# A change to a kernel

A Trainium2 kernel in raw Bass. Each change is traced through the code before it is run; then its result is given, and at the end why.

## The inputs

From the reference program:

~~~python
kernel_name = 'mk_decoder_preln_d1_seqx_r8_06e241'
~~~

The reference program's inputs, by name, type and shape:

~~~text
x: float32 [32, 64, 256]
ctx_1024: float32 [32, 64, 128]
L0_attn_Wq: float32 [256, 2048]
L0_attn_Wk: float32 [256, 2048]
L0_attn_Wv: float32 [256, 2048]
L0_attn_Ww: float32 [256, 2048]
L0_attn_cq: float32 [2048, 4]
L0_attn_ck: float32 [2048, 4]
L0_attn_cv: float32 [2048, 4]
L0_attn_Wf1: float32 [256, 128]
L0_attn_Wf2: float32 [128, 2048]
L0_attn_Wb: float32 [256, 16]
L0_attn_Wg1: float32 [256, 128]
L0_attn_Wg2: float32 [128, 2048]
L0_attn_bg2: float32 [2048]
L0_attn_norm_w: float32 [128]
L0_attn_Wo: float32 [2048, 256]
L0_xattn_Wq: float32 [256, 2048]
L0_xattn_Wk: float32 [128, 2048]
L0_xattn_Wv: float32 [128, 2048]
L0_xattn_Wo: float32 [2048, 256]
L0_xattn_gq: float32 [128]
L0_xattn_gk: float32 [128]
L0_ffn_gate_w: float32 [8, 256]
L0_ffn_expert_w: float32 [8, 256, 256]
L0_ffn_expert_b: float32 [8, 256]
~~~

## The kernel

This version passes the check below. Parts that the changes do not touch are left out, as marked.

~~~python
from contextlib import ExitStack, contextmanager
import numpy as np
import concourse.bass as bass
from concourse import mybir
F32 = mybir.dt.float32
BF16 = mybir.dt.bfloat16
ALU = mybir.AluOpType
ACT = mybir.ActivationFunctionType
AX = mybir.AxisListType
P = 128
B, T, HID = 32, 64, 256
TOKENS = B * T
CDIM = 128
H = 16
KH = HID // P
PAIRS = TOKENS // P
G = 512
NP = G // P
NS = G // T
GROUPS = TOKENS // G
UNITS = GROUPS * H
TAPS = 4
# ... lines 23 to 39 left out
    after = same & (s % T >= mid) & (s <= t)
    before = same & (s % T < mid) & (s > t)
# ... lines 42 to 46 left out
def stage_semaphores(nc):
    with ExitStack() as ctx:
# ... lines 49 to 53 left out
        with nc.Block() as block:
            @block.sync
            def _(sp):
                for s in used:
                    sp.sem_clear(s)
def layernorm_block(nc, sems, tag, x_all, xT_all, ident, load=None):
    with ExitStack() as ctx:
        def sb(name, shape, dt=F32):
            return ctx.enter_context(nc.sbuf_tensor(f"{tag}_{name}", shape, dt))
# ... lines 63 to 82 left out
        def _(sp):
            if load is not None:
                for dst, src in load:
                    sp.dma_start(dst, src).then_inc(loaded, 16)
        @block.vector
        def _(dve):
            dve.memset(eps[:], EPS).then_inc(eps_set, 1)
            if load is not None:
                dve.wait_ge(loaded, 16 * len(load))
# ... lines 92 to 105 left out
                    last = dve.tensor_scalar(xn[:, g % 2, p, :], x_all[:, q, :], moments[:, q, 0:1],
                                             rstd[:, q:q + 1], ALU.subtract, ALU.mult)
                last.then_inc(xn_done, 1)
        @block.scalar
        def _(act):
            act.wait_ge(eps_set, 1)
            act.wait_ge(moments_done, 1)
            act.activation(std[:], moments[:, :, 1], ACT.Sqrt, bias=eps[:]).then_inc(std_done, 1)
            for g in range(GROUPS):
                act.wait_ge(turned_done, g + 1)
                for k in range(KH):
                    last = act.copy(xT_all[:, k, g * G:(g + 1) * G], turned[g % 2 * KH + k][:])
                last.then_inc(kept, 1)
        @block.tensor
        def _(pe):
            for g in range(GROUPS):
                pe.wait_ge(xn_done, g + 1)
                if g >= 2:
                    pe.wait_ge(kept, g - 1)
                for k in range(KH):
                    for p in range(NP):
                        last = pe.transpose(turned[g % 2 * KH + k][:, p * P:(p + 1) * P],
                                            xn[:, g % 2, p, k * P:(k + 1) * P], ident)
                last.then_inc(turned_done, 1)
def lowrank_block(nc, sems, xT_all, f1T, g1T, beta, Wf1g1, Wb, ident, small):
    with ExitStack() as ctx:
        def sb(name, shape, dt=F32):
            return ctx.enter_context(nc.sbuf_tensor(name, shape, dt))
        def sem(name):
            return sems(name)
        bT = sb("bT", [H, TOKENS])
        banks = [ctx.enter_context(nc.psum_tensor(f"low{k}", [P, G], F32)) for k in range(3)]
        beta_ps = ctx.enter_context(nc.psum_tensor("beta_ps", [P, PAIRS, H], F32))
        low_done = sem("low_done")
        low_kept = sem("low_kept")
        bT_kept = sem("bT_kept")
        beta_turned = sem("beta_turned")
        beta_done = sem("beta_done")
        block = ctx.enter_context(nc.Block())
        @block.tensor
        def _(pe):
            for g in range(GROUPS):
                cols = slice(g * G, (g + 1) * G)
                if g >= 1:
                    pe.wait_ge(low_kept, 2 * g)
                    pe.wait_ge(bT_kept, g)
                for n in range(2):
                    for k in range(KH):
                        last = pe.matmul(banks[n][:], Wf1g1[:, k, n, :], xT_all[:, k, cols],
                                         start=(k == 0), stop=(k == KH - 1))
                for k in range(KH):
                    last = pe.matmul(banks[2][0:H, :], Wb[:, k, :], xT_all[:, k, cols],
                                     start=(k == 0), stop=(k == KH - 1))
                last.then_inc(low_done, 1)
            pe.wait_ge(bT_kept, GROUPS)
            for q in range(PAIRS):
                last = pe.transpose(beta_ps[:, q, :], bT[:, q * P:(q + 1) * P], ident[0:H, 0:H])
            last.then_inc(beta_turned, 1)
        @block.scalar
        def _(act):
            for g in range(GROUPS):
                cols = slice(g * G, (g + 1) * G)
                act.wait_ge(low_done, g + 1)
                act.activation(bT[:, cols], banks[2][0:H, :], ACT.Sigmoid).then_inc(bT_kept, 1)
                act.copy(f1T[:, cols], banks[0][:]).then_inc(low_kept, 1)
        @block.vector
        def _(dve):
            for g in range(GROUPS):
                dve.wait_ge(low_done, g + 1)
                dve.tensor_copy(g1T[:, g * G:(g + 1) * G], banks[1][:]).then_inc(low_kept, 1)
            dve.wait_ge(beta_turned, 1)
            dve.tensor_copy(beta.rearrange("p g h q -> p g q h"),
                            beta_ps[:].rearrange("p (g q) h -> p g q h", g=GROUPS)).then_inc(beta_done, 1)
def gsa_block(nc, sems, w_heads, x_all, xT_all, f1T, g1T, beta, Wo, consts):
    ident, span, causal = consts
    with ExitStack() as ctx:
        def sb(name, shape, dt=F32):
            return ctx.enter_context(nc.sbuf_tensor(name, shape, dt))
        def psum(name, shape, dt=F32):
            return ctx.enter_context(nc.psum_tensor(name, shape, dt))
# ... lines 186 to 192 stand in the diff
        expD = sb("expD", [P, G])
        expDneg = sb("expDneg", [P, G])
        gate = [sb(f"gate{i}", [P, G]) for i in range(2)]
        w2 = sb("w2", [P, G])
        wdec = [sb(f"wdec{i}", [P, G]) for i in range(2)]
        wdec_tok = sb("wdec_tok", [P, G])
        v_tok = [sb(f"v_tok{i}", [P, G]) for i in range(2)]
        qk = sb("qk", [P, G])
        score = sb("score", [P, G])
        probs = sb("probs", [P, G])
        pdec = sb("pdec", [P, G])
        pdec_chan = sb("pdec_chan", [P, G])
        mix = sb("mix", [P, G])
        osq = sb("osq", [P, G])
        o_tok = sb("o_tok", [P, G])
        o_chan = sb("o_chan", [P, G])
        ones = sb("ones", [P, P])
        half = sb("half", [P, 1])
        l2eps = sb("l2eps", [P, 1])
        zeros = sb("zeros", [P, G], BF16)
        hbias = sb("hbias", [P, 1])
        lnw = sb("lnw", [P, NP])
        rw = sb("rw", [P, NP])
        coef = [sb(f"coef{i}", [P, NP]) for i in range(2)]
        smax = sb("smax", [P, NP])
        nmax = sb("nmax", [P, NP])
        Z = sb("Z", [P, NP])
        Zeps = [sb(f"Zeps{i}", [P, NP]) for i in range(2)]
        ssq = sb("ssq", [P, NP])
        y = sb("y", [P, NP])
        lny = sb("lny", [P, NP])
        rho = sb("rho", [P, NP])
        bank0, bank1, bank2, bank3, bank4, bank5 = (psum(f"bank{n}", [P, G]) for n in range(6))
        outacc = [psum(f"outacc{n}", [P, 2, HID]) for n in range(2)]
        primed = {
            "tensor": "xq xk xv xw gx gate_x dtok dchan wsq att wdecT vT scores pdecT pv o oT wo",
            "scalar": "tapq tapk tapv tapw gabs gexp gln decay ndecay gate_th siluq siluk siluv siluw lnw_s rw_s "
                      "wdec_tok_s v_tok_s exps pdec_chan_s osq_s lny_s rho_s",
            "vector": "convq convk convv convw glog_s coef_s qk_s score_s smax_s nmax_s Zeps_s y_s mix_s "
                      "o_tok_s o_chan_s",
            "gpsimd": "w2_s wdec_s f1_s hbias_s pdec_s",
        }
        S = {n: sem(n) for names in primed.values() for n in names.split()}
        weights_in = [sem(f"weights_in{i}") for i in range(2)]
        consts_set = sem("consts_set")
        group_out = sem("group_out")
        block = ctx.enter_context(nc.Block())
        CONV = TAPS - 1
        def prime(eng, who):
            for n in primed[who].split():
                eng.sem_inc(S[n], 1)
        def done(n, times=1):
            return times * (n + 1) + 1
        def before(n, times=1):
            return times * n + 1
        def two_before(n):
            return n
        def run_units(eng, front, merged, group_start=None, group_end=None):
            front(0, 0)
            merged(-1, None, 1, outputs=False)
            with eng.Fori(0, GROUPS) as g:
                if group_start is not None:
                    group_start(g)
                with eng.Fori(0, H // 2) as j:
                    for par in range(2):
                        merged(g * H + j * 2 + par, j * 2 + par, par)
                if group_end is not None:
                    group_end(g)
        def pairs(t):
            return t[:].rearrange("p (q c) -> p q c", q=NP)
        def pc(t, p):
            return t[:, p * P:(p + 1) * P]
        @block.sync
        def _(sp):
            def load(n, h, par):
                sp.dma_start(hw[par][:], w_heads[h]).then_inc(weights_in[par], 16)
            load(0, 0, 0)
            load(1, 1, 1)
            with sp.Fori(0, UNITS // 2) as m:
                for par in range(2):
                    n = 2 * m + par
                    sp.wait_ge(S["gate_x"], done(n))
                    sp.wait_ge(S["hbias_s"], done(n))
                    sp.wait_ge(S["convw"], done(n, CONV))
                    load(n + 2, (n + 2) % H, par)
        @block.gpsimd
        def _(pool):
            prime(pool, "gpsimd")
            pool.memset(ones[:], 1.0).then_inc(consts_set, 1)
            pool.memset(half[:], 0.5).then_inc(consts_set, 1)
            pool.memset(l2eps[:], L2EPS).then_inc(consts_set, 1)
            pool.memset(zeros[:], 0.0).then_inc(consts_set, 1)
            pool.wait_ge(consts_set, 4)
            def front(n, par):
                pool.wait_ge(S["gx"], before(n))
                pool.tensor_copy(f1[:], f1T[:, bass.ts(n // H, G)]).then_inc(S["f1_s"], 1)
                pool.wait_ge(weights_in[par], 16 * (n // 2 + 1))
                pool.wait_ge(S["gate_th"], before(n))
                pool.tensor_tensor(hbias[:], hw[par][:, W_BIAS:W_BIAS + 1], half[:], ALU.mult)\
                    .then_inc(S["hbias_s"], 1)
            def merged(b, h, par, outputs=True):
                a, apar, n = b + 1, 1 - par, b + 2
                pool.wait_ge(S["siluw"], done(a))
                pool.wait_ge(S["wsq"], before(a))
                pool.tensor_tensor(w2[:], w[:], w[:], ALU.mult).then_inc(S["w2_s"], 1)
                pool.wait_ge(S["ndecay"], done(a))
                if outputs:
                    pool.wait_ge(S["pv"], two_before(a))
                pool.tensor_tensor(wdec[apar][:], w[:], expDneg[:], ALU.mult).then_inc(S["wdec_s"], 1)
                front(n, par)
                pool.wait_ge(S["exps"], done(a, NP))
                pool.wait_ge(S["pdecT"], before(a))
                pool.tensor_tensor(pdec[:], probs[:], expD[:], ALU.mult).then_inc(S["pdec_s"], 1)
            run_units(pool, front, merged)
        @block.tensor
        def _(pe):
            prime(pe, "tensor")
            pe.wait_ge(consts_set, 4)
            def project(n, par, bank, w_col, step):
                cols = bass.ts(n // H, G)
                for kk in range(KH):
                    last = pe.matmul(bank[:], hw[par][:, w_col + kk * P:w_col + (kk + 1) * P], xT_all[:, kk, cols],
                                     start=(kk == 0), stop=(kk == KH - 1))
                last.then_inc(S[step], 1)
            def f_q(n, par):
                pe.wait_ge(weights_in[par], 16 * (n // 2 + 1))
                pe.wait_ge(S["convv"], before(n, CONV))
                project(n, par, bank0, W_Q, "xq")
            def f_k(n, par):
                pe.wait_ge(S["convw"], before(n, CONV))
                project(n, par, bank1, W_K, "xk")
            def f_v(n, par):
                pe.wait_ge(S["convq"], done(n, CONV))
                project(n, par, bank0, W_V, "xv")
            def f_w(n, par):
                pe.wait_ge(S["convk"], done(n, CONV))
                project(n, par, bank1, W_W, "xw")
            def f_decay_logits(n, par):
                pe.wait_ge(S["f1_s"], done(n))
                pe.wait_ge(S["v_tok_s"], before(n))
                for p in range(NP):
                    last = pe.matmul(pc(bank5, p), pc(f1, p), hw[par][:, W_F2:W_F2 + P], start=True, stop=True)
                last.then_inc(S["gx"], 1)
            def f_decays(n, par):
                pe.wait_ge(S["glog_s"], done(n))
                for p in range(NP):
                    last = pe.matmul(pc(bank5, p), pc(glog, p), span, start=True, stop=True)
                last.then_inc(S["dchan"], 1)
                pe.wait_ge(S["score_s"], before(n))
                pe.matmul(bank2[:], span, glog[:], start=True, stop=True).then_inc(S["dtok"], 1)
            def f_gate(n, par, outputs=True):
                if outputs:
                    pe.wait_ge(S["o_tok_s"], two_before(n))
                cols = bass.ts(n // H, G)
                if not outputs:
                    pe.wait_ge(S["gate_th"], before(n))
                pe.matmul(bank4[:], hw[par][:, W_G2:W_G2 + P], g1T[:, cols], start=True, stop=True)\
                    .then_inc(S["gate_x"], 1)
            def front(n, par):
                f_q(n, par)
                f_k(n, par)
# ... lines 354 to 359 stand in the diff
                a, apar, n = b + 1, 1 - par, b + 2
                pe.wait_ge(S["siluk"], done(a))
# ... lines 362 to 368 stand in the diff
                    pe.wait_ge(S["o_chan_s"], before(b))
# ... lines 370 to 376 stand in the diff
                    last = pe.matmul(pc(bank5, p), pc(w2, p), ones[:], start=True, stop=True)
                last.then_inc(S["wsq"], 1)
                if outputs:
                    pe.wait_ge(S["pdec_chan_s"], done(b))
                    for s0 in range(0, G, T):
                        rows, p0 = s0 % P, s0 // P * P
                        t_halves = pdec_chan[:, p0:p0 + P].rearrange("m (u v t) -> m v u t", u=2, v=2)
                        o_halves = bank3[:, p0:p0 + P].rearrange("m (u v t) -> m v u t", u=2, v=2)
                        pe.matmul(o_halves[rows:rows + T, 1], wdec[par][:, s0:s0 + T], t_halves[:, 1],
                                  start=True, stop=True)
                        last = pe.matmul(o_halves[rows:rows + T // 2, 0], wdec[par][:, s0:s0 + T // 2],
                                         t_halves[:, 0], start=True, stop=True)
                    last.then_inc(S["pv"], 1)
                pe.wait_ge(S["wdec_s"], done(a))
                pe.wait_ge(S["lnw_s"], done(a))
                for p in range(NP):
                    last = pe.transpose(pc(bank5, p), pc(wdec[apar], p), ident)
                last.then_inc(S["wdecT"], 1)
                f_k(n, par)
                pe.wait_ge(S["qk_s"], done(a))
                pe.wait_ge(S["wdec_tok_s"], done(a))
                for p in range(NP):
                    last = pe.matmul(pc(bank2, p), pc(qk, p), pc(wdec_tok, p), start=True, stop=True)
                last.then_inc(S["scores"], 1)
                if outputs:
                    pe.wait_ge(S["mix_s"], done(b))
                    pe.wait_ge(S["gate_th"], done(a))
                    for p in range(NP):
                        last = pe.matmul(pc(bank4, p), pc(mix, p), pc(v_tok[par], p), start=True, stop=True)
                    last.then_inc(S["o"], 1)
                pe.wait_ge(S["siluv"], done(a))
                for p in range(NP):
                    last = pe.transpose(pc(bank5, p), pc(v, p), ident)
                last.then_inc(S["vT"], 1)
# ... lines 411 to 422 stand in the diff
                    for p in range(NP):
                        last = pe.matmul(outacc[p // 2][:, p % 2, :], pc(o_chan, p), Wo[:, bass.ts(h, HID)],
                                         start=False, stop=False, skip_group_check=True)
                    last.then_inc(S["wo"], 1)
            def group_start(g):
                pe.wait_ge(group_out, g + 1)
                for n in range(2):
                    pe.matmul(outacc[n][:].rearrange("p a c -> p (a c)"), zeros[:, 0:P], zeros[:],
                              start=True, stop=False, skip_group_check=True)
            run_units(pe, front, merged, group_start=group_start)
        @block.scalar
        def _(act):
            prime(act, "scalar")
            act.wait_ge(consts_set, 4)
            def tap(n, par, bank, dst, col, x_step, conv_step, free_waits):
                act.wait_ge(S[x_step], done(n))
                for s in free_waits:
                    act.wait_ge(S[s], before(n))
# ... lines 441 to 448 stand in the diff
                tap(n, par, bank0, v, 2, "xv", "tapv", ["vT"])
            def f_tapw(n, par):
                tap(n, par, bank1, w, 3, "xw", "tapw", ["w2_s", "wdec_s"])
            def f_log_sigmoid(n, par):
                act.wait_ge(S["gx"], done(n))
                act.wait_ge(S["glog_s"], before(n))
                act.activation(gtmp[:], bank5[:], ACT.Abs).then_inc(S["gabs"], 1)
                act.wait_ge(S["gabs"], done(n))
                act.activation(gtmp[:], gtmp[:], ACT.Exp, scale=-1.0).then_inc(S["gexp"], 1)
                act.wait_ge(S["gexp"], done(n))
                act.activation(gtmp[:], gtmp[:], ACT.Ln, bias=1.0).then_inc(S["gln"], 1)
            def f_decays(n, par):
                act.wait_ge(S["dchan"], done(n))
                act.wait_ge(S["wdec_s"], before(n))
                act.activation(expDneg[:], bank5[:], ACT.Exp, scale=-1.0).then_inc(S["ndecay"], 1)
                act.wait_ge(S["dtok"], done(n))
                act.wait_ge(S["pdec_s"], before(n))
# ... lines 466 to 472 stand in the diff
                act.wait_ge(S["gate_x"], done(n))
                act.wait_ge(S["hbias_s"], done(n))
                if outputs:
                    act.wait_ge(S["o_chan_s"], two_before(n))
# ... lines 477 to 487 stand in the diff
                a, apar, n = b + 1, 1 - par, b + 2
                if outputs:
# ... lines 490 to 496 stand in the diff
                act.wait_ge(S["coef_s"], before(a))
                act.activation(rw[:], lnw[:], ACT.Exp, scale=-0.5).then_inc(S["rw_s"], 1)
                act.wait_ge(S["wdecT"], done(a))
                act.wait_ge(S["scores"], before(a))
                act.copy(wdec_tok[:], bank5[:]).then_inc(S["wdec_tok_s"], 1)
                f_tapk(n, par)
                act.wait_ge(S["vT"], done(a))
                if outputs:
                    act.wait_ge(S["o"], two_before(a))
                act.copy(v_tok[apar][:], bank5[:]).then_inc(S["v_tok_s"], 1)
                if outputs:
                    act.wait_ge(S["o"], done(b))
                    act.wait_ge(S["y_s"], before(b))
                    for p in range(NP):
                        act.activation(pc(osq, p), pc(bank4, p), ACT.Square, accum_out=ssq[:, p:p + 1])\
                            .then_inc(S["osq_s"], 1)
                act.wait_ge(S["nmax_s"], done(a))
                act.wait_ge(S["pdec_s"], before(a))
                act.wait_ge(S["Zeps_s"], before(a))
                for p in range(NP):
                    act.activation(pc(probs, p), pc(score, p), ACT.Exp, bias=nmax[:, p:p + 1], scale=SCALE,
                                   accum_out=Z[:, p:p + 1]).then_inc(S["exps"], 1)
                f_tapv(n, par)
                if outputs:
                    act.wait_ge(S["y_s"], done(b))
                    act.activation(lny[:], y[:], ACT.Ln).then_inc(S["lny_s"], 1)
                    act.wait_ge(S["lny_s"], done(b))
                    act.wait_ge(S["o_tok_s"], before(b))
# ... lines 525 to 530 stand in the diff
        @block.vector
        def _(dve):
            prime(dve, "vector")
            dve.sem_inc(group_out, 1)
            dve.wait_ge(consts_set, 4)
            def conv(n, par, bank, dst, col, tap_step, conv_step):
                x3 = bank[:].rearrange("p (s t) -> p s t", s=NS)
                d3 = dst[:].rearrange("p (s t) -> p s t", s=NS)
                dve.wait_ge(S[tap_step], done(n))
                for shift in range(1, TAPS):
                    if shift > 1:
                        dve.wait_ge(S[conv_step], before(n, CONV) + shift - 1)
                    c = W_CONV + TAPS * col + TAPS - 1 - shift
                    dve.scalar_tensor_tensor(out=d3[:, :, shift:T], in0=x3[:, :, 0:T - shift],
# ... lines 545 to 551 stand in the diff
                conv(n, par, bank0, v, 2, "tapv", "convv")
            def f_convw(n, par):
                conv(n, par, bank1, w, 3, "tapw", "convw")
            def f_glog(n, par):
                dve.wait_ge(S["gln"], done(n))
                dve.wait_ge(S["dchan"], before(n))
                dve.wait_ge(S["dtok"], before(n))
                dve.scalar_tensor_tensor(out=glog[:], in0=bank5[:], scalar=0.0, in1=gtmp[:], op0=ALU.min,
                                         op1=ALU.subtract).then_inc(S["glog_s"], 1)
            def beta_of(i):
                return beta.rearrange("p g h q -> p (g h q)")[:, bass.ts(i, NP)]
            def front(n, par):
                f_convq(n, par)
                f_convk(n, par)
# ... lines 566 to 574 stand in the diff
                    for p in range(NP):
                        last = dve.scalar_tensor_tensor(out=pc(mix, p), in0=pc(bank3, p),
                                                        scalar=coef[par][:, p:p + 1], in1=causal,
                                                        op0=ALU.mult, op1=ALU.mult)
                    last.then_inc(S["mix_s"], 1)
                dve.wait_ge(S["rw_s"], done(a))
                if outputs:
                    dve.wait_ge(S["mix_s"], two_before(a))
                dve.tensor_tensor(coef[apar][:], rw[:], beta_of(a), ALU.mult).then_inc(S["coef_s"], 1)
                dve.wait_ge(S["coef_s"], done(a))
                dve.wait_ge(S["att"], done(a))
                dve.wait_ge(S["scores"], before(a))
                for p in range(NP):
                    last = dve.scalar_tensor_tensor(out=pc(qk, p), in0=pc(bank2, p), scalar=coef[apar][:, p:p + 1],
                                                    in1=causal, op0=ALU.mult, op1=ALU.mult)
                last.then_inc(S["qk_s"], 1)
                f_convk(n, par)
                dve.wait_ge(S["scores"], done(a))
                dve.wait_ge(S["exps"], before(a, NP))
                dve.tensor_tensor(score[:], bank2[:], expD[:], ALU.mult).then_inc(S["score_s"], 1)
                dve.wait_ge(S["score_s"], done(a))
                dve.tensor_reduce(smax[:], pairs(score), AX.X, ALU.max).then_inc(S["smax_s"], 1)
                dve.wait_ge(S["smax_s"], done(a))
                dve.tensor_scalar(nmax[:], smax[:], -SCALE, None, ALU.mult).then_inc(S["nmax_s"], 1)
                if outputs:
                    dve.wait_ge(S["osq_s"], done(b, NP))
                    dve.wait_ge(S["Zeps_s"], done(b))
                    dve.wait_ge(S["lny_s"], before(b))
                    dve.scalar_tensor_tensor(out=y[:], in0=ssq[:], scalar=4.0 / P, in1=Zeps[par][:], op0=ALU.mult,
                                             op1=ALU.add).then_inc(S["y_s"], 1)
                f_convv(n, par)
                dve.wait_ge(S["exps"], done(a, NP))
                if outputs:
                    dve.wait_ge(S["y_s"], two_before(a))
                dve.scalar_tensor_tensor(out=Zeps[apar][:], in0=Z[:], scalar=4.0 * EPS, in1=Z[:], op0=ALU.mult,
                                         op1=ALU.mult).then_inc(S["Zeps_s"], 1)
                if outputs:
                    dve.wait_ge(S["rho_s"], done(b))
                    dve.wait_ge(S["oT"], before(b))
                    for p in range(NP):
                        last = dve.tensor_scalar(pc(o_tok, p), pc(bank4, p), rho[:, p:p + 1], None, ALU.mult)
                    last.then_inc(S["o_tok_s"], 1)
                f_glog(n, par)
                f_convw(n, par)
                if outputs:
                    dve.wait_ge(S["oT"], done(b))
                    dve.wait_ge(S["gate_th"], done(b))
# ... lines 622 to 627 stand in the diff
                    xs = x_all[:, bass.ds(g * NP + 2 * m, 2), :]
                    last = dve.tensor_tensor(xs, xs, outacc[m][:], ALU.add)
                last.then_inc(group_out, 1)
            run_units(dve, front, merged, group_end=group_end)
def context_block(nc, sems, ctx_all, ctxT, gqk, xT_pad, ident, load):
    with ExitStack() as ctx:
        def sem(name):
            return sems(name)
        banks = [ctx.enter_context(nc.psum_tensor(f"ctx_turned{k}", [P, G], F32)) for k in range(2)]
        gq_gk = ctx.enter_context(nc.sbuf_tensor("gq_gk", [P, 2], F32))
        loaded = sem("ctx_loaded")
        turned = sem("ctx_turned")
        kept = sem("ctx_kept")
        gqk_done = sem("gqk_done")
        padded = sem("ctx_padded")
        block = ctx.enter_context(nc.Block())
        @block.sync
        def _(sp):
            for dst, src in load:
                sp.dma_start(gq_gk[:] if dst is None else dst, src).then_inc(loaded, 16)
        @block.gpsimd
        def _(pool):
            pool.memset(ctxT[:, TOKENS:TOKENS + G], 0.0).then_inc(padded, 1)
            pool.memset(xT_pad, 0.0).then_inc(padded, 1)
        @block.tensor
        def _(pe):
            pe.wait_ge(loaded, 16 * len(load))
            for g in range(GROUPS):
                if g >= 2:
                    pe.wait_ge(kept, g - 1)
                for p in range(NP):
                    last = pe.transpose(banks[g % 2][:, p * P:(p + 1) * P], ctx_all[:, g * NP + p, :], ident)
                last.then_inc(turned, 1)
        @block.scalar
        def _(act):
            for g in range(GROUPS):
                act.wait_ge(turned, g + 1)
                act.copy(ctxT[:, g * G:(g + 1) * G], banks[g % 2][:]).then_inc(kept, 1)
        @block.vector
        def _(dve):
            dve.wait_ge(loaded, 16 * len(load))
            dve.tensor_tensor(gqk[:], gq_gk[:, 0:1], gq_gk[:, 1:2], ALU.mult).then_inc(gqk_done, 1)
def cross_block(nc, sems, w_heads, x_all, xT_all, ctxT, gqk, Wo, ident):
    with ExitStack() as ctx:
        def sb(name, shape, dt=F32):
            return ctx.enter_context(nc.sbuf_tensor(f"x_{name}", shape, dt))
        def psum(name, shape, dt=F32):
            return ctx.enter_context(nc.psum_tensor(f"x_{name}", shape, dt))
        def sem(name):
            return sems(f"x_{name}")
        hw = [sb(f"head_weights{i}", [P, X_HEAD]) for i in range(2)]
        ctxg = sb("ctxg", [P, G])
        q = sb("q_chan", [P, G])
        q2 = sb("q2", [P, G])
        ksq = sb("ksq", [P, G])
        k_tok = sb("k_tok", [P, G])
        k = sb("k_chan", [P, G])
        v_tok = sb("v_tok", [P, G])
        score = sb("score", [P, NP, T])
        probs = sb("probs", [P, NP, T])
        wide = sb("wide", [P, NP, P])
        wide_chan = sb("wide_chan", [P, G])
        o_chan = sb("o_chan", [P, G])
        ones = sb("ones", [P, 1])
        eps = sb("eps", [P, 1])
        zeros = sb("zeros", [P, G], BF16)
        ssk = sb("ssk", [P, NP])
        ln2 = sb("ln2", [P, 2, NP])
        rk_rq = sb("rk_rq", [P, 2, NP])
        rq = sb("rq", [P, NP])
        smax = sb("smax", [P, NP])
        Z = sb("Z", [P, NP])
        rZ = sb("rZ", [P, NP])
        bank0, bank1, bank2, bank3, bank4, bank5 = (psum(f"bank{n}", [P, G]) for n in range(6))
        outacc = [psum(f"outacc{n}", [P, 2, HID]) for n in range(2)]
        primed = {
            "tensor": "xq xk xv qss kT scores probsT o wo",
            "scalar": "q_s q2_s ksq_s lnk lnq rkq exps wide_chan_s o_chan_s v_s k_s",
            "vector": "score_s smax_s sub_s Z_s rZ_s wide_s k_tok_s rq_s",
            "gpsimd": "ctxg_s",
        }
        S = {n: sem(n) for names in primed.values() for n in names.split()}
# ... lines 710 to 716 left out
        def done(n, times=1):
            return times * (n + 1) + 1
        def before(n, times=1):
# ... lines 720 to 730 left out
        def pc(t, p):
            return t[:, p * P:(p + 1) * P]
# ... lines 733 to 735 left out
        def _(sp):
            def load(n, h, par):
                sp.dma_start(hw[par][:], w_heads[h]).then_inc(weights_in[par], 16)
            load(0, 0, 0)
            load(1, 1, 1)
            with sp.Fori(0, UNITS // 2 - 1) as m:
                for par in range(2):
                    n = 2 * m + par
                    sp.wait_ge(S["xv"], done(n))
                    load(n + 2, (n + 2) % H, par)
            sp.wait_ge(S["xv"], done(UNITS - 2))
            load(UNITS, 0, 0)
# ... lines 748 to 761 left out
        def _(pe):
            prime(pe, "tensor")
            pe.wait_ge(consts_set, 4)
            def f_q(n, par):
                pe.wait_ge(weights_in[par], 16 * (n // 2 + 1))
                pe.wait_ge(S["lnq"], before(n))
                for kk in range(KH):
                    last = pe.matmul(bank0[:], hw[par][:, X_Q + kk * P:X_Q + (kk + 1) * P],
                                     xT_all[:, kk, bass.ts(n // H, G)], start=(kk == 0), stop=(kk == KH - 1))
                last.then_inc(S["xq"], 1)
            def f_k(n, par):
                pe.wait_ge(S["ctxg_s"], done(n))
                pe.wait_ge(S["k_tok_s"], before(n))
                for p in range(NP):
                    last = pe.matmul(pc(bank1, p), pc(ctxg, p), hw[par][:, X_K:X_K + P], start=True, stop=True)
                last.then_inc(S["xk"], 1)
            def f_v(n, par):
                pe.wait_ge(S["v_s"], before(n))
                for p in range(NP):
                    last = pe.matmul(pc(bank4, p), pc(ctxg, p), hw[par][:, X_V:X_V + P], start=True, stop=True)
                last.then_inc(S["xv"], 1)
            def f_qss(n, par):
                pe.wait_ge(S["q2_s"], done(n))
                pe.wait_ge(S["q_s"], done(n))
                for p in range(NP):
                    last = pe.matmul(bank0[:, p:p + 1], pc(q2, p), ones[:], start=True, stop=True)
                last.then_inc(S["qss"], 1)
            def f_kT(n, par):
                pe.wait_ge(S["k_tok_s"], done(n))
                pe.wait_ge(S["k_s"], before(n))
                for p in range(NP):
                    last = pe.transpose(pc(bank3, p), pc(k_tok, p), ident)
                last.then_inc(S["kT"], 1)
            def front(n, par):
                f_q(n, par)
# ... lines 797 to 800 left out
            def merged(i, h, par):
# ... lines 802 to 805 left out
                for p in range(NP):
                    for half in range(2):
                        at = slice(p * P + half * T, p * P + (half + 1) * T)
                        last = pe.matmul(bank2[half * T:(half + 1) * T, p * T:(p + 1) * T], q[:, at], k[:, at],
                                         start=True, stop=True)
                last.then_inc(S["scores"], 1)
                f_q(n, npar)
# ... lines 813 to 815 left out
                for p in range(NP):
                    last = pe.transpose(pc(bank5, p), wide[:, p, :], ident)
# ... lines 818 to 821 left out
                for p in range(NP):
                    last = pe.matmul(pc(bank2, p), pc(v_tok, p), pc(wide_chan, p), start=True, stop=True)
# ... lines 824 to 826 left out
                for p in range(NP):
                    last = pe.matmul(outacc[p // 2][:, p % 2, :], pc(o_chan, p), Wo[:, bass.ts(h, HID)],
# ... lines 829 to 837 left out
        def _(act):
# ... lines 839 to 841 left out
            def f_q(n, par):
                act.wait_ge(S["xq"], done(n))
                act.wait_ge(S["scores"], before(n))
                act.copy(q[:], bank0[:]).then_inc(S["q_s"], 1)
                act.wait_ge(S["qss"], before(n))
                act.activation(q2[:], bank0[:], ACT.Square).then_inc(S["q2_s"], 1)
            def f_ksq(n, par):
                act.wait_ge(S["xk"], done(n))
                act.wait_ge(S["lnk"], before(n))
                for p in range(NP):
                    act.activation(pc(ksq, p), pc(bank1, p), ACT.Square, accum_out=ssk[:, p:p + 1])\
                        .then_inc(S["ksq_s"], 1)
            def f_norms(n, par):
# ... lines 855 to 858 left out
                act.activation(ln2[:, 1, :], bank0[:, 0:NP], ACT.Ln, bias=eps[:], scale=1.0 / P)\
# ... lines 860 to 873 left out
            def front(n, par):
                f_q(n, par)
# ... lines 876 to 879 left out
            def merged(i, h, par):
# ... lines 881 to 884 left out
                f_q(n, npar)
# ... lines 886 to 892 left out
                act.copy(o_chan[:], bank2[:]).then_inc(S["o_chan_s"], 1)
# ... lines 894 to 897 left out
        def _(dve):
# ... lines 899 to 901 left out
            def front(n, par):
# ... lines 903 to 906 left out
                for p in range(NP):
                    last = dve.tensor_scalar(pc(k_tok, p), pc(bank1, p), rk_rq[:, 0, p:p + 1], None, ALU.mult)
                last.then_inc(S["k_tok_s"], 1)
            def merged(i, h, par):
                s3 = bank2[:, 0:NP * T].rearrange("p (q t) -> p q t", q=NP)
# ... lines 912 to 937 left out
def experts_block(nc, sems, x_all, xT_all, gate_w, experts, expert_b, lower, ident, load, out_view):
    EP = E // 2
    RING = 4
    with ExitStack() as ctx:
        def sb(name, shape, dt=F32):
            return ctx.enter_context(nc.sbuf_tensor(f"e_{name}", shape, dt))
# ... lines 944 to 971 left out
        S = {n: sem(n) for names in primed.values() for n in names.split()}
# ... lines 973 to 979 left out
        def done(n, times=1):
            return times * (n + 1) + 1
        def before(n, times=1):
# ... lines 983 to 986 left out
        def _(sp):
            for dst, src in load:
                sp.dma_start(dst, src).then_inc(loaded, 16)
            with sp.Fori(0, GROUPS) as g:
                sp.wait_ge(S["y_s"], done(g, 2 * YS))
                sp.dma_start(out_view[:, bass.ds(g * NP, NP), :], x_all[:, bass.ds(g * NP, NP), :])\
                    .then_inc(stored, 16)
            sp.wait_ge(stored, 16 * GROUPS)
# ... lines 995 to 1003 left out
        def _(pe):
            prime(pe, "tensor")
            pe.wait_ge(loaded, 16 * len(load))
# ... lines 1007 to 1049 left out
        def _(dve):
            prime(dve, "vector")
            dve.wait_ge(loaded, 16 * len(load))
# ... lines 1053 to 1103 left out
def decoder_layer(nc, ins, outs):
    with ExitStack() as ctx:
        def sb(name, shape, dt=F32):
            return ctx.enter_context(nc.sbuf_tensor(name, shape, dt))
# ... lines 1108 to 1113 left out
        with ExitStack() as stage:
# ... lines 1115 to 1125 left out
            layernorm_block(nc, sems, "ln1", x_all, xT_all, ident, load=[
# ... lines 1127 to 1167 left out
def layout(inputs):
# ... lines 1169 to 1172 left out
    conv = np.stack([a[f"L0_attn_c{n}"].reshape(H, P, TAPS) for n in "qkv"] +
                    [a["L0_attn_cv"].reshape(H, P, TAPS)], axis=2).reshape(H, P, 4 * TAPS)
    w_heads = np.concatenate(
        [by_head(a[f"L0_attn_W{n}"]) for n in "qkvw"] + [by_head(a["L0_attn_Wf2"]), by_head(a["L0_attn_Wg2"]),
         conv, a["L0_attn_bg2"].reshape(H, P, 1)], axis=2)
# ... lines 1178 to 1207 left out
~~~

## The check

Each version is built for the chip and then run in the instruction-level simulator with its race detector on. The run must end, and the outputs must be finite and agree with the reference within bounds. A version can fail by a data race, a semaphore race, a deadlock, NaN or inf, wrong values, a read of memory that it has not written, or a refusal by the build. The simulator fills memory that was never written with NaN and refuses most reads of bytes that still belong to an earlier tile. The race detector takes semaphore waits and drains, with what follows from them, as order. Queue order serves between TensorE's matmuls and transposes, except in the row-tile case below; on another engine it does not order a compute instruction's write after an earlier compute instruction's read, whatever the distance. It also counts as data races, when nothing orders them, two engines on one PSUM bank and 32-partition quadrant, reads included; two matmuls from different row tiles of one tiling mode into one bank and quadrant; and two Pool instructions in which different Q7 cores both read or both write the same 16 partitions, the cores being counted from each operand's start partition. A wait on an engine's compute instruction covers its earlier compute instructions. Most reads of SBUF or PSUM bytes last written under another tensor's name are refused, padding included.

## Change 1, to the kernel above

~~~diff
--- before.py
+++ after.py
@@ -186,7 +186,8 @@
         def sem(name):
             return sems(name)
         hw = [sb(f"head_weights{i}", [P, W_HEAD]) for i in range(2)]
-        q, k, v, w = (sb(f"{n}_chan", [P, G]) for n in "qkvw")
+        q = [sb(f"q_chan{i}", [P, G]) for i in range(2)]
+        k, v, w = (sb(f"{n}_chan", [P, G]) for n in "kvw")
         f1 = sb("f1_static", [P, G])
         glog = sb("glog", [P, G])
         gtmp = sb("gtmp", [P, G])
@@ -354,6 +355,7 @@
                 f_decay_logits(n, par)
                 f_v(n, par)
                 f_w(n, par)
+                f_q(n + 1, 1 - par)
                 f_decays(n, par)
                 f_gate(n, par, outputs=False)
             def merged(b, h, par, outputs=True):
@@ -362,7 +364,7 @@
                 pe.wait_ge(S["siluq"], done(a))
                 pe.wait_ge(S["decay"], done(a))
                 for p in range(NP):
-                    last = pe.matmul(pc(bank2, p), pc(k, p), pc(q, p), start=True, stop=True)
+                    last = pe.matmul(pc(bank2, p), pc(k, p), pc(q[apar], p), start=True, stop=True)
                 last.then_inc(S["att"], 1)
                 if outputs:
                     pe.wait_ge(S["pdec_s"], done(b))
@@ -370,7 +372,6 @@
                     for p in range(NP):
                         last = pe.transpose(pc(bank3, p), pc(pdec, p), ident)
                     last.then_inc(S["pdecT"], 1)
-                f_q(n, par)
                 pe.wait_ge(S["w2_s"], done(a))
                 pe.wait_ge(S["ndecay"], done(a))
                 for p in range(NP):
@@ -411,12 +412,13 @@
                 f_v(n, par)
                 f_decay_logits(n, par)
                 f_w(n, par)
+                f_q(n + 1, apar)
+                f_decays(n, par)
                 if outputs:
                     pe.wait_ge(S["o_tok_s"], done(b))
                     for p in range(NP):
                         last = pe.transpose(pc(bank3, p), pc(o_tok, p), ident)
                     last.then_inc(S["oT"], 1)
-                f_decays(n, par)
                 f_gate(n, par, outputs)
                 if outputs:
                     pe.wait_ge(S["o_chan_s"], done(b))
@@ -441,8 +443,10 @@
                 c = W_CONV + TAPS * col + TAPS - 1
                 act.activation(dst[:], bank[:], ACT.Copy, scale=hw[par][:, c:c + 1])\
                     .then_inc(S[conv_step], 1)
-            def f_tapq(n, par):
-                tap(n, par, bank0, q, 0, "xq", "tapq", ["att"])
+            def f_tapq(n, par, first=False):
+                if not first:
+                    act.wait_ge(S["att"], two_before(n))
+                tap(n, par, bank0, q[par], 0, "xq", "tapq", [])
             def f_tapk(n, par):
                 tap(n, par, bank1, k, 1, "xk", "tapk", ["att"])
             def f_tapv(n, par):
@@ -466,7 +470,7 @@
                 act.activation(expD[:], bank2[:], ACT.Exp).then_inc(S["decay"], 1)
             def f_silus(n, par, outputs):
                 act.preload_act_table_set("silu_and_others")
-                for t, c, s in ((w, "convw", "siluw"), (k, "convk", "siluk"), (q, "convq", "siluq"),
+                for t, c, s in ((w, "convw", "siluw"), (k, "convk", "siluk"), (q[par], "convq", "siluq"),
                                 (v, "convv", "siluv")):
                     act.wait_ge(S[c], done(n, CONV))
                     act.activation(t[:], t[:], ACT.Silu).then_inc(S[s], 1)
@@ -477,11 +481,12 @@
                 act.activation(gate[par][:], bank4[:], ACT.Tanh, bias=hbias[:], scale=0.5).then_inc(S["gate_th"], 1)
                 act.preload_act_table_set("natural_log_exp_and_others")
             def front(n, par):
-                f_tapq(n, par)
+                f_tapq(n, par, first=True)
                 f_tapk(n, par)
                 f_log_sigmoid(n, par)
                 f_tapv(n, par)
                 f_tapw(n, par)
+                f_tapq(n + 1, 1 - par)
                 f_decays(n, par)
                 f_silus(n, par, outputs=False)
             def merged(b, h, par, outputs=True):
@@ -490,7 +495,6 @@
                     act.wait_ge(S["pdecT"], done(b))
                     act.wait_ge(S["pv"], before(b))
                     act.copy(pdec_chan[:], bank3[:]).then_inc(S["pdec_chan_s"], 1)
-                f_tapq(n, par)
                 act.wait_ge(S["wsq"], done(a))
                 act.activation(lnw[:], pairs(bank5)[:, :, 0], ACT.Ln, bias=l2eps[:]).then_inc(S["lnw_s"], 1)
                 act.wait_ge(S["lnw_s"], done(a))
@@ -525,6 +529,7 @@
                     act.activation(rho[:], lny[:], ACT.Exp, scale=-0.5).then_inc(S["rho_s"], 1)
                 f_log_sigmoid(n, par)
                 f_tapw(n, par)
+                f_tapq(n + 1, apar)
                 f_decays(n, par)
                 f_silus(n, par, outputs)
             run_units(act, front, merged)
@@ -545,7 +550,7 @@
                                              scalar=hw[par][:, c:c + 1], in1=d3[:, :, shift:T],
                                              op0=ALU.mult, op1=ALU.add).then_inc(S[conv_step], 1)
             def f_convq(n, par):
-                conv(n, par, bank0, q, 0, "tapq", "convq")
+                conv(n, par, bank0, q[par], 0, "tapq", "convq")
             def f_convk(n, par):
                 conv(n, par, bank1, k, 1, "tapk", "convk")
             def f_convv(n, par):
@@ -566,9 +571,9 @@
                 f_convv(n, par)
                 f_glog(n, par)
                 f_convw(n, par)
+                f_convq(n + 1, 1 - par)
             def merged(b, h, par, outputs=True):
                 a, apar, n = b + 1, 1 - par, b + 2
-                f_convq(n, par)
                 if outputs:
                     dve.wait_ge(S["pv"], done(b))
                     dve.wait_ge(S["o"], before(b))
@@ -622,6 +627,7 @@
                     dve.wait_ge(S["wo"], before(b))
                     dve.scalar_tensor_tensor(out=o_chan[:], in0=gate[par][:], scalar=1.0, in1=bank3[:],
                                              op0=ALU.add, op1=ALU.mult).then_inc(S["o_chan_s"], 1)
+                f_convq(n + 1, apar)
             def group_end(g):
                 dve.wait_ge(S["wo"], before(g * H + H))
                 for m in range(2):
~~~

### Trace

1. The hunks, in order.
- `q` becomes a list of two [128, 512] F32 tiles; k, v, w stay single.
- PE `front`: adds `f_q(n + 1, 1 - par)` between `f_w` and `f_decays` (bank0, `xq`).
- PE `merged`: `att` reads `q[apar]` (bank2).
- PE `merged`: the early `f_q(n, par)` is removed.
- PE `merged`: `f_q(n + 1, apar)` is added after `f_w`, and `f_decays` moves ahead of the `oT` transposes (banks 0, 5, 2, 3).
- ACT: `f_tapq` writes `q[par]`, with wait `two_before(n)` on `att`, skipped when `first`.
- ACT `f_silus` uses `q[par]`.
- ACT `front` adds `f_tapq(n + 1, 1 - par)` after `f_tapw`; in `merged`, `f_tapq` moves to one unit ahead, after `f_tapw`.
- DVE: `convq` uses `q[par]`; `f_convq(n + 1, 1 - par)` is added at the end of `front`, and in `merged` the call moves to the end as `f_convq(n + 1, apar)`.
- The sync and Pool streams have no hunk.

2. The new q tiles. Growth is one tile of 512 × 4 = 2048 bytes per partition; the total cannot be formed from the printed lines. Are the names clean? `q_chan0` is first written by `f_tapq(0, 0, first=True)`, `q_chan1` by `f_tapq(1, 1)` in `front`, each as a full [P, G] write before conv, silu or matmul reads it. Closed by those writes.

3. Parity. In `merged(b)`, a = b+1, apar = 1 - par, n = b+2, where par is the parity of b and of n. Unit a has parity apar, so `att(a)` reads `q[apar]`, and n+1 = b+3 also has parity apar. First trip, b = -1, par = 1: a = 0 reads `q[0]`, and `f_tapq(2, 0)` writes `q[0]`. Middle trip, b = 10, par = 0: a = 11 reads `q[1]`, and unit 13 goes into `q[1]`. Consistent.

4. Can tapq(n+1) overwrite `q[apar]` while `att(a)` still reads it? `act.wait_ge(S["att"], two_before(n))` called with n+1 waits for value n+1. `att` is primed with 1, so unit a = n-1 raises it to n+1. The wait covers exactly that reader. For unit 1 in `front` it waits for 1, the priming. Silu(a) ran earlier on ACT and precedes `att(a)` through `siluq`. This one holds.

5. bank0. `f_q(n+1)` waits `S["convv"]` at `before(n+1, 3)` = 3(n+1)+1, so convv(n) has finished reading bank0; convv follows tapv through `tapv`. Afterwards `f_v(n+1)` waits `convq` at `done(n+1, 3)`, and convq waits `tapq`. So the bank passes PE, ACT, DVE, PE with a wait at each hand-over. The Trainium skill's PSUM page makes any two engines on one bank and quadrant a collision, and these waits exclude it.

6. Does the moved `f_decays` break bank5, bank2 or bank3? `dchan` waits `glog_s(n)`, after glog read bank5; `dtok` waits `score_s` at `before(n)`, unit a, after score read bank2 and the earlier `expD`. Bank3 for `oT` still waits `o_tok_s(b)`. On DVE, `o_tok(b)` precedes `f_glog(n)` and needs only `rho_s(b)` and `oT` of b-1, both earlier than this point. No cycle appears.

7. Does the order of the new calls cycle? PE issues `f_w(n)`, `f_q(n+1)`, `f_decays(n)`, `oT(b)`, gate. ACT issues tapw(n), tapq(n+1), decays, silus. DVE issues glog, convw(n), o_chan(b), convq(n+1). `f_q(n+1)` needs convv(n), earlier on DVE. o_chan needs `oT(b)` and `gate_th(b)`, neither of which needs convq(n+1). silus(n) needs convq(n), which the previous trip finished. Steady state runs.

8. Weights for the one-ahead projection. `f_q` still has `pe.wait_ge(weights_in[par], 16 * (n // 2 + 1))`. First trip: `f_q(2, 0)` waits for 32 on `weights_in[0]`, that is loads 0 and 2. Load 2 waits `gate_x`, `hbias_s` and `convw` of unit 0, all produced in `front(0, 0)` streams without needing unit 2. Middle: `f_q(13, 1)` waits 16·7 = 112, loads 1, 3, …, 13; load 13 waits unit 11, whose gate and convw belong to the previous trip. Fine.

9. Last trip. TOKENS = 2048, GROUPS = 4, UNITS = 64. `run_units` ends with b = 3·16 + 7·2 + 1 = 63, par = 1, apar = 0, n = 65. The new call is `f_q(66, 0)`. It waits on `weights_in[0]` for 16·(66 // 2 + 1) = 16·34 = 544. How many loads hit parity 0? The sync stream does `load(0, 0, 0)`, then `sp.Fori(0, UNITS // 2)`, m = 0..31, one parity-0 load per trip: `load(2m + 2, ..., 0)`, units 2 to 64. That is 1 + 32 = 33 loads, 33·16 = 528.

10. Is 528 against 544 a miscount? Check with the old code: its greatest call was `f_q(65, 1)`, waiting 16·(32 + 1) = 528 on parity 1, where loads 1, 3, …, 65 number 33 and give 528. So the loader matches the old furthest unit exactly, with no load for unit 66. `weights_in` is incremented only in `load`, and no hunk adds one.

11. Consequence. PE stops in `merged(63)` before `f_decays(65)`, `oT(63)` and `wo(63)`. ACT stops at tapq(66) on `xq`; DVE stops in o_chan(63) on `oT` at `done(63)`, so `group_end(3)` never gets its `wo` value. Nothing else raises `weights_in[0]`: sync has finished its loop. The block cannot end.

12. Weighing. The q buffering, bank0 hand-overs and moved decays are ordered by waits. The shortfall of one 16-step in `weights_in[0]` is met on every schedule, at the last unit of the stage's first run. The forecast is a hang in the simulator, with PE waiting for 544 on a semaphore that stays at 528.

Verdict before the run: it deadlocks (chance of passing: 3 in 100).

### Result

The version deadlocked.

~~~text
DeadlockException: Deadlock detected!
simulate(): machine quiescent with 6 timeline(s) still parked — deadlock:
  The program has branches, so an instruction said to be still to come may never run.
  Core 0: PE is stuck at I-860 (EventSemaphore, just before kernel.py:315): weights_in0 (Sem176) is 528 and must be >= 544. Everything found on this core that adds to it has run; SP I-345 (DMACopy, kernel.py:269) is the last in program order.
  Core 0: SP is stuck at I-1557 (EventSemaphore, just before kernel.py:58): barrier_Pool_Activation_PE_DVE_SP_release (Sem97) is 0 and must be >= 1. PL I-1560 (EventSemaphore) would add 4, but comes 1 instruction after I-1559, where PL is stuck; 8 more instructions would add to it.
  Core 0: PL is stuck at I-1559 (EventSemaphore): barrier_Pool_Activation_PE_DVE_SP_gather (Sem96) is 1 and must be >= 4. SP I-1651 (Drain, just after kernel.py:58) would add 1, but comes 83 instructions after I-1557, where SP is stuck; 34 more instructions would add to it.
  Core 0: ACT is stuck at I-1188 (Activation, kernel.py:444): xq (Sem115) is 67 and must be >= 68. PE I-745 (Matmult, kernel.py:315) adds 1 on each pass of its loop, and PE is stuck in that loop at I-860; 1 more instruction would add to it.
  Core 0: DVE is stuck at I-1502 (EventSemaphore, just before kernel.py:628): oT (Sem131) is 64 and must be >= 65. PE I-757 (Matmult, kernel.py:420) adds 1 on each pass of its loop, and PE is stuck in that loop at I-860; 1 more instruction would add to it.
~~~

## Trying a fix

Steps 9 to 11 found this fault. PE's line has `weights_in0` at 528 against 544: 33 loads of 16, where `f_q(66, 0)` needs 34. ACT on `xq` (67 of 68) and DVE on `oT` (64 of 65) follow from PE. A repair must supply load 66 once unit 64 has released `hw[0]`; lowering the wait would leave stale weights.

~~~diff
--- before.py
+++ after.py
@@ -277,4 +277,8 @@
                     sp.wait_ge(S["convw"], done(n, CONV))
                     load(n + 2, (n + 2) % H, par)
+            sp.wait_ge(S["gate_x"], done(UNITS))
+            sp.wait_ge(S["hbias_s"], done(UNITS))
+            sp.wait_ge(S["convw"], done(UNITS, CONV))
+            load(UNITS + 2, (UNITS + 2) % H, 0)
         @block.gpsimd
         def _(pool):
~~~

The tail load brings `weights_in[0]` to 34 · 16 = 544. Its waits concern unit 64, which `merged(62)` finishes before PE reaches `f_q(66, 0)`, so no cycle forms and no reader of `hw[0]` remains. Head index 66 % 16 = 2 is valid, and token group 66 // 16 = 4 was already read by units 64 and 65. No space is added. A race in the moved calls that the hang hid is the remaining risk; the waits recounted for them appear sufficient. Chance of passing: 88 in 100.

The patched version passed the check.

The run confirms that load 66 ends the hang and that the moved projections, `q[par]` and `f_decays` pass beside it; the patched version was not run on a chip. The patch cures the fault and gives up no part of the change. Its cost is one more load, for a projection whose result no output uses. The "must" in the try is too strong: as no output uses projection 66, leaving out the calls for unit 66 on PE, ACT and DVE together would also remove the wait; no run tested that. Running the sync loop one more trip would also supply load 66, but it adds a load 67 whose completion no wait in this block covers; no run tested that either.

## Why change 1 failed

The rule is the code's own count: a slot must receive 16 for every load that its furthest `f_q` waits for, and only `load` adds to `weights_in`. Before the change the furthest projection and the furthest load were the same unit, 65, so both slots balanced. A chip would hang as well (not run): the Trainium skill's page on hangs lists unsatisfiable semaphore waits as a cause.

The trace in hindsight. Step 9 decided it, and step 10 ruled out a miscount by checking the pair against the old furthest call. Step 11 named the places where ACT and DVE would stop, and the message shows both. The failing run reached the last unit, so steps 7 and 8 on steady state held. The patched version, which adds only sync-stream lines, passed; that settles in the simulator the points closed in steps 2 to 6 on `q[par]`, bank0 and the moved `f_decays`.

To carry over. When a change makes a consumer run further ahead, compute its largest wait value in the last trip and count the producer's increments per slot, here `f_q` against the sync stream's `load`.
